# Causal attention, id-routed gating and router-chosen expert layers with layer norms

A Trainium2 kernel in raw Bass, and a series of changes to it. Each change is traced through the code, then its result is given.

The kernel is one block with a program per engine; PE, Vector, Activation, Pool and SP are ordered only by explicit semaphores. Attention runs 16 steps (4 batches by 4 groups of 4 heads) over fp16 high and low halves, with QT and KT in three rotating buffers and scores, values and projections in eight fixed PSUM banks. QT holds even heads in partitions 0 to 63 and odd heads in 64 to 127, with the other half zeroed, so that one matmul covers a head pair's KT block. After the output projection and the first layer norm, tokens are scattered by expert into 9 sorted tiles plus 2 dense ones, and a layer-two loop handles these 11 tiles with expert numbers that PE loads from `tile_i`. A router then picks experts for a third, weight-streamed layer whose rows Pool scatters to the output.

## The inputs

The reference program's inputs, by name, type and shape:

~~~text
x: float32 [4, 256, 256]
itok_BxS_13_99985: int32 [4, 256]
ctx_2048: float32 [4, 256, 256]
L0_attn_q_proj: float32 [256, 256]
L0_attn_k_proj: float32 [256, 256]
L0_attn_v_proj: float32 [256, 256]
L0_attn_o_proj: float32 [256, 256]
L0_ffn_Wr: float32 [256, 4]
L0_ffn_br: float32 [4]
L0_ffn_Wg: float32 [4, 256, 1024]
L0_ffn_Wu: float32 [4, 256, 1024]
L0_ffn_Wd: float32 [4, 1024, 256]
~~~

## The kernel

This version passes the check below. Parts that the changes do not touch are left out, as marked.

~~~python
from contextlib import ExitStack
import numpy as np
import concourse.bass as bass
import concourse.mybir as mybir
F32, F16, BF16, I32, U8 = (mybir.dt.float32, mybir.dt.float16, mybir.dt.bfloat16, mybir.dt.int32,
                          mybir.dt.uint8)
ALU, ACT, AX = mybir.AluOpType, mybir.ActivationFunctionType, mybir.AxisListType
P = 128
B, S, D = 4, 256, 256
H, DK = 16, 16
E, F = 4, 1024
T = B * S
NT = T // P
TB = S // P
NK = D // P
NF = F // P
NS = NT + E - 1
NA = NT - TB
NSA = NA + E - 1
DENSE_AT = (3, 6)
assert NSA + TB == NS and len(DENSE_AT) == TB
G = 4
NG = H // G
PAIRS = H // 2
STEPS = B * NG
AHEAD = NG + 1
EARLY = STEPS - AHEAD - 2
SLOT = 64
LAST_T, LAST_O = (7, 6), (4, 5)
HEAD = 32
RINGO = 6
VW = DK + 1
VROW = H * VW + HEAD - VW + 1
ROW = D + 2
VOCAB_PART = 12500 // E
W_SCALE = 256.0
EPS = 1e-5
NEG = -3.0e38
PAD_TOKEN = 4096.0
NOWHERE = 8192.0
LOGIT_LAG = 6
PARTS = ((0, 6), (6, NS))
PART_BANK = (6, 7)
AHEAD3 = 3
NR3 = (E - 1) * T + NS * P
CH = 1024
NCTX = E * NK * D // CH
EW = 2 * NK * F + NF * D
NCH = NCTX + E * EW // CH
RING = 4
LATE = 7
WINDOW = 3
WARM_START, WARM_GAP = 30, 8
DOWN = 2 * NK * F
def build(nc, x_tok, xT, ids, wqkvT, woT, ctxT, Wr, br, Wf, out):
    ctx = ExitStack()
    with ctx:
        def sb(name, shape, dt):
            return ctx.enter_context(nc.sbuf_tensor(name, shape, dt))
        def sem(name):
            return ctx.enter_context(nc.semaphore(name))
        wf_hi8 = sb("wf_hi", [P, 2 * E * EW], U8)
        wf_lo8 = sb("wf_lo", [P, 2 * E * EW], U8)
        wf_hi, wf_lo = wf_hi8[:, :].bitcast(F16), wf_lo8[:, :].bitcast(F16)
        ring = sb("ring", [P, RING * CH], F32)
# ... lines 66 to 116 left out
        ARENA = 73504
# ... lines 118 to 140 left out
        QT = [QT0, QT1, wf_hi[:, tail:tail + H * S].rearrange("p (h t) -> p h t", h=H)]
        KT = [KT0, KT1, wf_hi[:, tail + H * S:].rearrange("p (h t) -> p h t", h=PAIRS)]
        Vs = carve([NT, VROW], F32)
        Pf = [carve([3, G * P], F32) for _ in range(2)]
        OS = [carve([S], F32) for _ in range(RINGO)]
# ... lines 146 to 155 left out
        XS = carve([NS, ROW], F32)
# ... lines 157 to 181 left out
        def h_of(i):
            return first_hi[i % AHEAD3], first_lo[i % AHEAD3]
        ps = ctx.enter_context(nc.psum_tensor("ps", [P, 8, 512], F32))
        def ps16(k, rows=slice(0, P)):
            return ps[rows, k, :].bitcast(F16)
        sorted2 = nc.dram_tensor("sorted2", [NSA * P, ROW], F32, kind="Internal").ap()
        sorted3 = nc.dram_tensor("sorted3", [NR3, ROW], F32, kind="Internal").ap()
        in_ids, in_wo, in_xtok, in_r = (sem(n) for n in ("in_ids", "in_wo", "in_xtok", "in_r"))
        in_wqkv = [sem(f"in_wqkv{k}") for k in range(NK)]
        in_xT = [sem(f"in_xT{b}") for b in range(B)]
        in_ch = [sem(f"in_ch{r}") for r in range(RING)]
        in_late = [sem(f"in_late{r}") for r in range(LATE)]
        const_z, const_r, const_s, const_m, const_q2, row_z, fillrow = (sem(n) for n in (
            "const_z", "const_r", "const_s", "const_m", "const_q2", "row_z", "fillrow"))
        filled = sem("filled")
        w_hi, w_lo, x_hi, x_lo, c_hi, c_lo = (sem(n) for n in ("w_hi", "w_lo", "x_hi", "x_lo", "c_hi", "c_lo"))
        proj_qk, proj_v, qkv_hi, qkv_lo = (sem(n) for n in ("proj_qk", "proj_v", "qkv_hi", "qkv_lo"))
        kT_rdy, qT_rdy, kT_done, q_even, q_odd = (sem(n) for n in ("kT_rdy", "qT_rdy", "kT_done", "q_even", "q_odd"))
        s_rdy, maxed, mT_done, m_row = (sem(n) for n in (
            "s_rdy", "maxed", "mT_done", "m_row"))
        st_rdy, exped, av_rdy, o_sb, oS_rdy, o_norm = (sem(n) for n in (
            "st_rdy", "exped", "av_rdy", "o_sb", "oS_rdy", "o_norm"))
        oT_rdy, oT_hi, oT_lo, wo_rdy, res1, bn1, mv1, rs1, x1_rdy = (sem(n) for n in (
            "oT_rdy", "oT_hi", "oT_lo", "wo_rdy", "res1", "bn1", "mv1", "rs1", "x1_rdy"))
        link_v, link_g = sem("link_v"), sem("link_g")
        oh_rdy, cnt_rdy, cnt_sb, pos_rdy, tile_rdy = (sem(n) for n in ("oh_rdy", "cnt_rdy", "cnt_sb", "pos_rdy", "tile_rdy"))
        scat2, scat3 = sem("scat2"), sem("scat3")
        scat_out = [sem(f"scat_out{i}") for i in range(2)]
        ld2 = [sem(f"ld2_{i}") for i in range(NSA)]
        ld3 = [sem(f"ld3_{i}") for i in range(NS)]
        a2T, a2hi, a2lo, z_rdy, sg2, h2, h2T, h2hi, h2lo, y2, r2, bn2, mv2, rs2, x2_rdy, x2T_rdy, x2T_sb, lg_rdy = (
            sem(n) for n in ("a2T", "a2hi", "a2lo", "z_rdy", "sg2", "h2", "h2T", "h2hi", "h2lo", "y2", "r2", "bn2", "mv2",
# ... lines 214 to 221 left out
        def bank_qk(tt):
            return (0, 2, 3, 5)[tt] if tt < 2 * TB else 0
        def bank_v(tt):
            return (1, 7, 4, 6)[tt] if tt < 2 * TB else 7
        bank_kT, bank_qT = bank_qk, bank_v
        def back_bank(b, qt):
            return (4, 5)[qt] if b == B - 1 else (7, 0)[qt] if b == B - 2 else 7
        def out_bank(b):
            return 1 if b == B - 2 else 7
        def project_bank(b):
            return 2 if b == B - 2 else 7
        def project_at(b):
            return 3 if b < B - 1 else 2
        def v_heads(tt):
            return Vs[:, tt, 0:H * VW].rearrange("p (h c) -> p h c", h=H)
        def stacked_at(step):
            return 2 * TB + step // 2 if step % 2 == 0 and 2 * TB + step // 2 < NT else None
        def projected_at(step):
            return 2 * TB + (step + 1) // 2 if step % 2 == 1 and 2 * TB + (step + 1) // 2 < NT else None
        def chunk_dst(c, hi):
            if c < NCTX:
                return (ctx_hi if hi else ctx_lo)[:, c * CH:(c + 1) * CH]
            c -= NCTX
            return (wf_hi if hi else wf_lo)[:, c * CH:(c + 1) * CH]
        def chunk_src(c):
            return ring[:, (c % RING) * CH:(c % RING + 1) * CH]
# ... lines 248 to 252 left out
        ATT_LO = (0, 1, 1, 1, 1, 0, 1, 1, 1, 0, 1, 1, 0, 2, 0, 0)
        ATT_CHUNKS = sum(ATT_LO)
        RING_CHUNKS = NCH - LATE
        EC = EW // CH
        GU = 2 * NK * F // CH
        BETWEEN = 2 * TB
        ENDING = ((2,), (1, 1), (1, 1), (1, 1))
        assert len(ATT_LO) == STEPS and ATT_CHUNKS + BETWEEN + WINDOW + sum(map(sum, ENDING)) == NCH
        assert NCH - sum(map(sum, ENDING)) <= RING_CHUNKS < NCH - sum(map(sum, ENDING)) + RING
        CTX_AT = 8
        ORDER = [NCTX + e * EC + c for e in range(E) for c in range(GU)]
        ORDER = ORDER[:CTX_AT] + list(range(NCTX)) + ORDER[CTX_AT:]
        GATES = len(ORDER)
        ORDER += [NCTX + e * EC + c for e in range(E) for c in range(GU, EC)]
        assert sorted(ORDER) == list(range(NCH)) and ATT_CHUNKS <= CTX_AT + NCTX + (E - 2) * GU // 2
        def dense_before(i):
            return sum(at < i for at in DENSE_AT)
        def sorted_before(i):
            return i - dense_before(i)
        def dense_of(i):
            return dense_before(i) if i in DENSE_AT else None
        def sorted_of(i):
            return sorted_before(i) if i not in DENSE_AT else None
        def dense_h(j, e):
            return hh[:, e * D:(e + 1) * D]
        def staged(n):
            if n >= NCH - LATE:
                return late[n - (NCH - LATE)], in_late[n - (NCH - LATE)], 16
            r = n % RING
            return ring[:, r * CH:(r + 1) * CH], in_ch[r], 16 * (n // RING + 1)
        block = ctx.enter_context(nc.Block())
        @block.sync
        def _(sp):
# ... lines 286 to 314 left out
            def max_rows(b):
                sp.wait_ge(mT_done, b + 1)
                if b == 0:
                    sp.wait_ge(const_z, 1)
                    sp.wait_ge(const_q2, 2)
                row = 3 * DK
                rows = QT[b % 3][row:row + 1, :, :].rearrange("o h (t k r) -> o k (h t) r", t=TB, r=32)
                for k in range(4):
                    sp.dma_start(rows[:, k], mT[b % 2][32 * k:32 * (k + 1), :]).then_inc(m_row, 16)
            max_rows(0)
            n = used = 0
            for step in range(STEPS):
# ... lines 327 to 331 left out
                while n < min(used + RING, RING_CHUNKS):
                    load(n)
                    n += 1
            sp.wait_ge(scat2, 16 * NA)
            for i in range(NS):
                k = sorted_of(i)
# ... lines 338 to 349 left out
        def _(pool):
            g = nc.gpsimd
            links = [0]
            def link(ins):
                links[0] += 1
                ins.then_inc(link_g, 1)
                pool.wait_ge(link_g, links[0])
            g.iota(tiles[:, :], pattern=[[1, NS]], base=0, channel_multiplier=0,
                   allow_small_or_imprecise_dtypes=True)
# ... lines 359 to 382 left out
            g.memset(Vs[:, :, H * VW:VROW], 0.0)
            link(g.memset(maskS[:, :, :].bitcast(F32), 0.0))
            g.affine_select(out=identB[:, :], in_=identB[:, :], compare_op=ALU.not_equal, fill=1.0,
                            base=0, pattern=[[-1, P]], channel_multiplier=1)
            g.affine_select(out=maskS[:, :, :], in_=maskS[:, :, :], compare_op=ALU.is_ge, fill=NEG,
                            base=0, pattern=[[0, G], [-1, P]], channel_multiplier=1).then_inc(const_m, 1)
            g.memset(identF[:, :], 0.0)
            link(g.memset(maskT[:, :, :].bitcast(F32), 0.0))
            g.affine_select(out=identF[:, :], in_=identF[:, :], compare_op=ALU.not_equal, fill=1.0,
                            base=0, pattern=[[-1, P]], channel_multiplier=1)
            g.affine_select(out=maskT[:, :, :], in_=maskT[:, :, :], compare_op=ALU.is_ge, fill=NEG,
                            base=0, pattern=[[0, G], [1, P]], channel_multiplier=-1).then_inc(const_m, 1)
            pool.wait_ge(const_m, 2)
            link(g.memset(QT[0][SLOT:P, 0::2, :].bitcast(F32), 0.0))
            g.memset(QT[0][0:SLOT, 1::2, :].bitcast(F32), 0.0).then_inc(const_z, 1)
            pool.wait_ge(const_z, 1)
            link(g.memset(QT[2][SLOT:P, 0::2, :].bitcast(F32), 0.0))
            g.memset(QT[2][0:SLOT, 1::2, :].bitcast(F32), 0.0).then_inc(const_q2, 1)
            link(g.memset(QT[1][SLOT:P, 0::2, :].bitcast(F32), 0.0))
            g.memset(QT[1][0:SLOT, 1::2, :].bitcast(F32), 0.0).then_inc(const_q2, 1)
            pool.wait_ge(const_q2, 2)
            link(g.memset(fill[:, :], 0.0))
            g.memset(fill[:, D:D + 1], PAD_TOKEN).then_inc(fillrow, 1)
            g.memset(minus_half[:, :], -0.5)
            g.memset(X1[:, :, D + 1:D + 2], 0.0)
            link(g.iota(X1[:, :, D], pattern=[[P, NT]], base=0, channel_multiplier=1,
                        allow_small_or_imprecise_dtypes=True))
            def inv_std(var, n, out_sem):
                link(g.tensor_scalar(veps[:, 0:n], var, EPS, None, ALU.add))
                g.tensor_tensor(rstd[:, 0:n], veps[:, 0:n], minus_half[:, 0:n], ALU.pow).then_inc(out_sem, 1)
            def scatter2(b):
                for j in range(TB):
                    tt = TB * b + j
                    pool.wait_ge(x1_rdy, tt + 1)
                    g.indirect_dma_start(sorted2[:, :], bass.IndirectOffsetOnAxis(ap=pos_i[:, tt:tt + 1], axis=0),
                                         X1[:, tt, :], None, bounds_check=NSA * P - 1,
                                         oob_is_err=False).then_inc(scat2, 16)
            pool.wait_ge(st_rdy, 2 * NG)
            g.memset(QT[0][DK * 2:SLOT, 1::2, :].bitcast(F32), 0.0).then_inc(row_z, 1)
            pool.wait_ge(filled, 32)
            pool.wait_ge(pos_rdy, 1)
            for b in range(B - 1):
                pool.wait_ge(mv1, TB * (b + 1))
                inv_std(mv[:, :, 1], TB, rs1)
                if b == 1:
                    for j, at_ in enumerate(DENSE_AT):
                        g.tensor_copy(XS[:, at_, D:D + 2], X1[:, NA + j, D:D + 2]).then_inc(id_rdy, 1)
                scatter2(b)
            for j in range(TB):
                tt = NA + j
                pool.wait_ge(mv1, tt + 1)
                link(g.tensor_scalar(veps[:, j:j + 1], mv[:, j, 1:2], EPS, None, ALU.add))
                g.tensor_tensor(rstd[:, j:j + 1], veps[:, j:j + 1], minus_half[:, 0:1], ALU.pow).then_inc(rs1, 1)
            def inv_std2(i):
                pool.wait_ge(mv2, i + 1)
                link(g.tensor_scalar(veps[:, i % 2:i % 2 + 1], mv[:, i % 2, 1:2], EPS, None, ALU.add))
                g.tensor_tensor(rstd[:, i % 2:i % 2 + 1], veps[:, i % 2:i % 2 + 1], minus_half[:, 0:1],
                                ALU.pow).then_inc(rs2, 1)
            def scatter3(part, i):
                pool.wait_ge(pos_rdy, part + 2)
                pool.wait_ge(w_rdy, part + 1)
                g.indirect_dma_start(sorted3[:, :], bass.IndirectOffsetOnAxis(ap=pos_i[:, i:i + 1], axis=0),
                                     XS[:, i, :], None, bounds_check=NR3 - 1,
# ... lines 446 to 456 left out
            def back(i, p):
                pool.wait_ge(mv3, i + 1)
                g.tensor_scalar(veps[:, p:p + 1], mv[:, p, 1:2], EPS, None, ALU.add).then_inc(ve3, 1)
                pool.wait_ge(ve3, i + 1)
                g.tensor_tensor(rstd[:, p:p + 1], veps[:, p:p + 1], minus_half[:, 0:1], ALU.pow).then_inc(rs3, 1)
                pool.wait_ge(f3, i + 1)
                g.indirect_dma_start(out, bass.IndirectOffsetOnAxis(ap=out_i[:, p:p + 1], axis=0),
                                     fin[p], None, bounds_check=T - 1,
# ... lines 465 to 467 left out
            for i in range(2):
                pool.wait_ge(scat_out[i], 16 * ((NS + 1 - i) // 2))
        @block.scalar
        def _(act):
            a = nc.scalar
            def split_hi(n):
                src, arrived, value = staged(n)
                act.wait_ge(arrived, value)
                if ORDER[n] < NCTX:
                    act.wait_ge(proj_v, NT)
                a.activation(chunk_dst(ORDER[n], True), src, ACT.Copy, scale=W_SCALE).then_inc(c_hi, 1)
            def x_split(b):
                act.wait_ge(in_xT[b], 16)
                a.activation(xTv_hi[:, :, b * S:(b + 1) * S], xT_st[:, :, b * S:(b + 1) * S],
                             ACT.Copy).then_inc(x_hi, 1)
# ... lines 483 to 498 left out
            def value_copy(tt):
                act.wait_ge(proj_v, tt + 1)
                a.activation(v_heads(tt)[:, :, 0:DK],
                             ps[:, bank_v(tt), 0:D].rearrange("p (h c) -> p h c", h=H), ACT.Copy,
                             scale=1 / W_SCALE).then_inc(qkv_hi, 1)
# ... lines 504 to 522 left out
            def o_copy(n):
                act.wait_ge(av_rdy, n + 1)
                if n >= RINGO:
                    act.wait_ge(oS_rdy, TB * ((n - RINGO) // NG + 1))
                a.activation(OS[n % RINGO], ps[:, 6, 0:S], ACT.Copy).then_inc(o_sb, 1)
# ... lines 528 to 581 left out
            def exps_router(part):
                first, last = PARTS[part]
                act.wait_ge(lg_sb, part + 1)
                a.activation(ex[:, first:last, :], lg[:, first:last, :], ACT.Exp).then_inc(ex_rdy, 1)
# ... lines 586 to 683 left out
        def _(dve):
            v = nc.vector
            links = [0]
            def link(ins):
                links[0] += 1
                ins.then_inc(link_v, 1)
                dve.wait_ge(link_v, links[0])
# ... lines 691 to 695 left out
            def slot_tiles(which, n):
                link(v.tensor_tensor(over[:, :, :], run[:, :, n - 1:n].to_broadcast([P, E, NT]),
                                     steps[:, 0:NT].unsqueeze(1).to_broadcast([P, E, NT]), ALU.is_gt))
                link(v.reduce_sum(nt_e[:, :], over[:, :, :], AX.X))
                link(v.tensor_tensor_scan(end_e[:, :], reset[:, 0, 1:1 + E], nt_e[:, :], 0.0, ALU.mult, ALU.add))
                link(v.tensor_tensor(tile_ge[:, :, :], tiles[:, :].unsqueeze(2).to_broadcast([P, NS, E - 1]),
                                     end_e[:, 0:E - 1].unsqueeze(1).to_broadcast([P, NS, E - 1]), ALU.is_ge))
                link(v.reduce_sum(tile_e[:, :], tile_ge[:, :, :], AX.X))
                v.tensor_copy(tile_i[:, which, :], tile_e[:, :]).then_inc(tile_rdy, 1)
            def running():
                link(v.tensor_tensor_scan(run[:, :, :].rearrange("p e i -> p (e i)"),
                                          reset[:, :, :].rearrange("p e i -> p (e i)"),
                                          cnt[:, :, :].rearrange("p e i -> p (e i)"), 0.0, ALU.mult, ALU.add))
            def counts():
                dve.wait_ge(cnt_rdy, 1)
                v.tensor_copy(cum[:, 0:NA, :], ps[:, 7, 0:NA * E].rearrange("p (i e) -> p i e", e=E))
                v.tensor_copy(cnt[:, :, 0:NA], ps[:, 7, 256:256 + NA * E].rearrange("p (i e) -> p e i", e=E)
                              ).then_inc(cnt_sb, 1)
            def slots():
                link(v.tensor_tensor(base_e[:, :], end_e[:, :], nt_e[:, :], ALU.subtract))
                link(v.tensor_tensor(run[:, :, 0:NA], run[:, :, 0:NA], cnt[:, :, 0:NA], ALU.subtract))
                link(v.scalar_tensor_tensor(out=run[:, :, 0:NA], in0=base_e[:, :].unsqueeze(2).to_broadcast([P, E, NA]),
                                            scalar=float(P), in1=run[:, :, 0:NA], op0=ALU.mult, op1=ALU.add))
                link(v.tensor_tensor(where[:, 0:NA, :], cum[:, 0:NA, :],
                                     run[:, :, 0:NA].rearrange("p e i -> p i e"), ALU.add))
                link(v.tensor_tensor(where[:, 0:NA, :], where[:, 0:NA, :], oh[:, 0:NA, :], ALU.mult))
                link(v.reduce_sum(pos[:, 0:NA], where[:, 0:NA, :], AX.X))
                v.tensor_copy(pos_i[:, 0:NA], pos[:, 0:NA]).then_inc(pos_rdy, 1)
            def logits(part):
                r = slice(*PARTS[part])
# ... lines 726 to 733 left out
                v.tensor_tensor(lg[:, r, :], lg[:, r, :], top[:, r].unsqueeze(2).to_broadcast([P, n, E]),
                                ALU.subtract).then_inc(lg_sb, 1)
            def top_expert(part):
                r = slice(*PARTS[part])
# ... lines 738 to 745 left out
                v.tensor_tensor(oh[:, r, :], ohf[:, r, :], valid[:, r].unsqueeze(2).to_broadcast([P, n, E]),
                                ALU.mult).then_inc(oh_rdy, 1)
            def top_weight(part):
                r = slice(*PARTS[part])
# ... lines 750 to 752 left out
                link(v.reciprocal(top[:, r], top[:, r]))
                v.tensor_scalar(XS[:, r, D + 1], top[:, r], 1 / W_SCALE, None, ALU.mult).then_inc(w_rdy, 1)
            def places(part):
                first, last = PARTS[part]
                r, n = slice(first, last), last - first
                dve.wait_ge(cnt_rdy, part + 2)
                dve.wait_ge(scat2, 16 * NA)
                v.tensor_copy(cnt[:, :, r], ps[:, PART_BANK[part], 256:256 + n * E].rearrange("p (i e) -> p e i", e=E))
                link(v.tensor_tensor(cum[:, r, :], ps[:, PART_BANK[part], 0:n * E].rearrange("p (i e) -> p i e", e=E),
# ... lines 762 to 772 left out
                link(v.tensor_tensor(tile_ge[:, :, :], tile_ge[:, :, :],
                                     jump[:, 0:E - 1].unsqueeze(1).to_broadcast([P, NS, E - 1]), ALU.mult))
                link(v.reduce_sum(tile_row[:, :], tile_ge[:, :, :], AX.X))
                v.tensor_tensor(row_i[:, :], tile_row[:, :], steps[:, :], ALU.add).then_inc(row_rdy, 1)
            dve.wait_ge(in_ids, 16)
            v.memset(ge[:, 0, :], 1.0)
            v.memset(ge[:, E, :], 0.0)
            for e in range(1, E):
                ins = v.tensor_scalar(ge[:, e, :], ids_sb[:, :], float(e * VOCAB_PART), None, ALU.is_ge)
            link(ins)
            v.tensor_tensor(oh[:, 0:NA, :].rearrange("p i e -> p e i"), ge[:, 0:E, 0:NA], ge[:, 1:E + 1, 0:NA],
                            ALU.subtract).then_inc(oh_rdy, 1)
            counts()
            dve.wait_ge(cnt_sb, 1)
            running()
            slot_tiles(0, NA)
            def x_low(b):
                dve.wait_ge(x_hi, b + 1)
                t = slice(b * S, (b + 1) * S)
                v.tensor_tensor(xTv_lo[:, :, t], xT_st[:, :, t], xTv_hi[:, :, t], ALU.subtract).then_inc(x_lo, 1)
            x_low(0)
            for k in range(NK):
                dve.wait_ge(w_hi, k + 1)
                v.scalar_tensor_tensor(out=wqkv_lo[:, k], in0=wqkv_st[:, k], scalar=W_SCALE, in1=wqkv_hi[:, k],
                                       op0=ALU.mult, op1=ALU.subtract).then_inc(w_lo, 1)
            x_low(1)
            def proj_lo(tt):
                j = tt % 2
                qk = ps[:, bank_qk(tt), :].rearrange("p (s h c) -> p s h c", s=2, h=H)
                for lo, src, hi in ((
                        (Ks[j][:, :, 1, :], qk[:, 1], Ks[j][:, :, 0, :]),
                        (Qs[j][:, :, 2, :], qk[:, 0], Qs[j][:, :, 0, :]))):
                    dve.wait_ge(qkv_hi, 3 * tt + 2)
                    v.scalar_tensor_tensor(out=lo, in0=src, scalar=1 / W_SCALE, in1=hi,
                                           op0=ALU.mult, op1=ALU.subtract).then_inc(qkv_lo, 1)
            def stacks(tt):
                b, j = divmod(tt, TB)
                dve.wait_ge(kT_rdy, tt + 1)
                v.tensor_copy(KT[b % 3][:, :, j * P:(j + 1) * P],
                              ps16(bank_kT(tt)).rearrange("p (h t) -> p h t", h=PAIRS)).then_inc(kT_done, 1)
                dve.wait_ge(qT_rdy, tt + 1)
                v.tensor_copy(QT[b % 3][0:SLOT, 0::2, j * P:(j + 1) * P],
                              ps16(bank_qT(tt), slice(0, SLOT)).rearrange("p (h t) -> p h t", h=PAIRS)
                              ).then_inc(q_even, 1)
            def maxima(b, g, between=None):
                n = NG * b + g
                dst = Mn[b % 2].rearrange("p (h t) -> p t h", t=TB)[:, :, G * g:G * (g + 1)]
                if g == 0 and b >= 2:
                    dve.wait_ge(mT_done, b - 1)
                dve.wait_ge(s_rdy, 2 * n + 1)
                v.tensor_reduce(dst[:, 0], ps[:, 0, :].rearrange("p (a k) -> p a k", a=G),
                                AX.X, ALU.max, negate=True).then_inc(maxed, 1)
                if between is not None:
                    between()
                dve.wait_ge(s_rdy, 2 * n + 2)
                v.tensor_reduce(dst[:, 1],
                                ps[:, 1:3, :].rearrange("p c (a k) -> p a c k", a=G),
                                AX.XY, ALU.max, negate=True).then_inc(maxed, 1)
            def max_T(b):
                dve.wait_ge(maxed, 2 * NG * (b + 1))
                if b >= 2:
                    dve.wait_ge(m_row, 64 * (b - 1))
                v.transpose(mT[b % 2], Mn[b % 2]).then_inc(mT_done, 1)
            def outputs(b, qt):
                o = ps[:, back_bank(b, qt), :].rearrange("p (h c) -> p h c", c=HEAD)
# ... lines 838 to 841 left out
                v.tensor_tensor(On[:, qt, :].rearrange("p (h c) -> p h c", c=DK), o[:, :, 0:DK],
                                Or[:, qt, :].unsqueeze(2).to_broadcast([P, H, DK]), ALU.mult).then_inc(o_norm, 1)
            def o_lo(b):
                dve.wait_ge(oT_hi, b + 1)
                if b >= 1:
                    dve.wait_ge(wo_rdy, TB * b)
                v.tensor_tensor(OT_lo, ps[:, out_bank(b), :].rearrange("p (j k t) -> p j k t", j=TB, k=NK), OT_hi,
                                ALU.subtract).then_inc(oT_lo, 1)
            def residual(b):
                for j in range(TB):
# ... lines 852 to 854 left out
                    v.scalar_tensor_tensor(out=X1[:, tt, 0:D], in0=ps[:, project_bank(b), j * D:(j + 1) * D],
                                           scalar=1 / W_SCALE, in1=X1[:, tt, 0:D], op0=ALU.mult, op1=ALU.add).then_inc(res1, 1)
            def stats1(b):
                for j in range(TB):
# ... lines 859 to 867 left out
            def norm1(b):
                dve.wait_ge(rs1, b + 1)
                for j in range(TB):
                    tt = TB * b + j
                    dve.wait_ge(mv1, tt + 1)
                    v.tensor_scalar(X1[:, tt, 0:D], X1[:, tt, 0:D], mv[:, j, 0:1], rstd[:, j:j + 1],
                                    ALU.subtract, ALU.mult).then_inc(x1_rdy, 1)
            proj_lo(0)
            proj_lo(1)
            stacks(0)
            stacks(1)
            maxima(0, 0)
            proj_lo(2)
            maxima(0, 1)
            maxima(0, 2)
            maxima(0, 3)
            max_T(0)
            x_low(2)
            proj_lo(3)
            stacks(2)
            proj_lo(2 * TB)
            stacks(3)
            link(v.tensor_tensor(pick[:, :, :], ge[:, 0:E, NA:NT], ge[:, 1:E + 1, NA:NT], ALU.subtract))
            v.tensor_scalar(pick[:, :, :], pick[:, :, :], 1 / W_SCALE, None, ALU.mult).then_inc(pick_rdy, 1)
            slots()
            x_low(3)
            maxima(1, 0)
            dve.wait_ge(w_hi, NK + 1)
            v.scalar_tensor_tensor(out=wo_lo, in0=wo_st, scalar=W_SCALE, in1=wo_hi,
                                   op0=ALU.mult, op1=ALU.subtract).then_inc(w_lo, 1)
            n = 0
            for step in range(STEPS):
                b, g = divmod(step, NG)
                if step + AHEAD < STEPS and step != EARLY + 1:
                    if 1 <= b < B - 1 and g == 1:
                        maxima(*divmod(step + AHEAD, NG), between=lambda: outputs(b - 1, 0))
                    else:
# ... lines 905 to 941 left out
            for j in range(TB):
# ... lines 943 to 945 left out
                v.tensor_tensor(OT_lo[:, j], ps[:, LAST_T[j], 0:D].rearrange("p (k t) -> p k t", k=NK), OT_hi[:, j],
                                ALU.subtract).then_inc(oT_lo_last, 1)
            def last_residual(j):
                tt = NT - TB + j
                dve.wait_ge(wo_rdy, tt + 1)
                v.scalar_tensor_tensor(out=X1[:, tt, 0:D], in0=ps[:, LAST_O[j], 0:D], scalar=1 / W_SCALE,
                                       in1=X1[:, tt, 0:D], op0=ALU.mult, op1=ALU.add).then_inc(res1, 1)
                dve.wait_ge(res1, tt + 1)
                v.bn_stats(st[:, j, :], X1[:, tt, 0:D]).then_inc(bn1, 1)
            def last_mean(j):
                tt = NT - TB + j
                dve.wait_ge(bn1, tt + 1)
                v.bn_aggr(mv[:, j, :], st[:, j, :]).then_inc(mv1, 1)
            def last_norm(j):
                dve.wait_ge(rs1, B + j)
                v.tensor_scalar(XS[:, DENSE_AT[j], 0:D], X1[:, NA + j, 0:D], mv[:, j, 0:1], rstd[:, j:j + 1],
                                ALU.subtract, ALU.mult).then_inc(x1_rdy, 1)
            for j in range(TB):
                last_residual(j)
                last_mean(j)
            def dense_low(j, half):
                dve.wait_ge(bhhi, 2 * j + half + 1)
                v.tensor_tensor(h_lo[:, 4 * half:4 * half + 4], ps[:, (2, 7)[half], :].rearrange("p (k t) -> p k t", t=P),
                                h_hi[:, 4 * half:4 * half + 4], ALU.subtract).then_inc(bhlo, 1)
            inv = 1 / W_SCALE
            for s in range(NS + LOGIT_LAG):
# ... lines 972 to 1045 left out
            def x_lo3(i):
                dve.wait_ge(a3hi, i + 1)
                v.tensor_tensor(a_lo[i % 2], ps[:, 6, 0:D].rearrange("p (k t) -> p k t", k=NK),
                                a_hi[i % 2], ALU.subtract).then_inc(a3lo, 1)
# ... lines 1050 to 1082 left out
            def ending(i):
                statistics(i)
                finish(i)
# ... lines 1086 to 1113 left out
        def _(pe):
# ... lines 1115 to 1120 left out
            def three(dst, x_h, x_l, w_h, w_l, nk):
                for k in range(nk):
                    for m, (xs, ws) in enumerate(((x_h, w_h), (x_h, w_l), (x_l, w_h))):
                        last = t.matmul(dst, xs(k), ws(k), start=(k == 0 and m == 0), stop=(k == nk - 1 and m == 2))
                return last
            def keep_warm(n, moving, bank=6):
                for _ in range(n):
                    t.matmul(ps[:, bank, 0:moving.shape[-1]], ones[:, :], moving, start=True, stop=True)
# ... lines 1129 to 1131 left out
            def qkv(tt):
                tok = slice(tt * P, (tt + 1) * P)
                xh = lambda k: xTv_hi[:, k, tok]
                xl = lambda k: xTv_lo[:, k, tok]
                three(ps[:, bank_qk(tt), :], xh, xl, lambda k: wqkv_hi[:, k, 0:2 * D],
                      lambda k: wqkv_lo[:, k, 0:2 * D], NK).then_inc(proj_qk, 1)
                if tt < NT - 1:
                    value_product(tt)
# ... lines 1140 to 1150 left out
            def stack_T(tt):
                j = tt % 2
                pe.wait_ge(qkv_lo, 2 * tt + 2)
                pe.wait_ge(qkv_hi, 3 * tt + 3)
                for a in range(PAIRS):
                    last = t.transpose(ps16(bank_kT(tt))[:, a * P:(a + 1) * P],
                                       Ks[j][:, 2 * a:2 * a + 2].rearrange("p h s c -> p (h s c)"), identH[:, :])
                last.then_inc(kT_rdy, 1)
                for a in range(PAIRS):
                    last = t.transpose(ps16(bank_qT(tt))[:, a * P:(a + 1) * P],
                                       Qs[j][:, 2 * a:2 * a + 2].rearrange("p h s c -> p (h s c)"), identH[:, :])
                last.then_inc(qT_rdy, 1)
            def scores(b, g):
                n = NG * b + g
                q, k = QT[b % 3], KT[b % 3]
                step = n - AHEAD
                if step == -1:
                    pe.wait_ge(qkv_lo, 2 * 2 * TB + 2)
                elif step >= 1:
                    if stacked_at(step - 1) is not None:
                        pe.wait_ge(kT_done, stacked_at(step - 1) + 1)
                    elif projected_at(step - 1) is not None:
                        pe.wait_ge(qkv_lo, 2 * projected_at(step - 1) + 2)
                if g == 0:
                    pe.wait_ge(kT_done, TB * (b + 1))
                    pe.wait_ge(q_even, TB * (b + 1))
                    pe.wait_ge(q_odd, TB * (b + 1))
                    if b >= 3:
                        pe.wait_ge(row_z, 1)
                if n >= 1:
                    pe.wait_ge(maxed, 2 * n - 1)
                for bank, qt, kt in ((0, 0, 0), (1, 1, 0), (2, 1, 1)):
                    if bank == 1 and n >= 1:
                        pe.wait_ge(maxed, 2 * n)
                    diag = qt == kt
                    if diag:
                        t.matmul(ps[:, bank, :], identB[:, :], maskS[:, :, :].rearrange("p a k -> p (a k)"),
                                 start=True, stop=False)
                    for i in range(G):
                        h = G * g + i
                        last = t.matmul(ps[:, bank, i * P:(i + 1) * P], q[:, h, qt * P:(qt + 1) * P],
                                        k[:, h // 2, kt * P:(kt + 1) * P], start=not diag,
                                        stop=(not diag) or i == G - 1)
                    if bank != 1:
                        last.then_inc(s_rdy, 1)
            def scores_T(b, g):
                n = NG * b + g
                q, k = QT[b % 3], KT[b % 3]
                if g == 0:
                    pe.wait_ge(m_row, 64 * (b + 1))
                for bank, kt, qt in ((3, 0, 0), (4, 0, 1), (5, 1, 1)):
                    if n >= 1 and bank == 3:
# ... lines 1203 to 1216 left out
            def values(n):
                b, g = divmod(n, NG)
                pe.wait_ge(exped, 2 * n + 2)
                if n >= 1:
                    pe.wait_ge(o_sb, n)
                for kt in range(TB):
                    for i in range(G):
# ... lines 1224 to 1228 left out
            def out_S(b, qt):
                pe.wait_ge(o_sb, NG * (b + 1))
                if back_bank(b, qt) == 7:
                    if qt == 1:
                        pe.wait_ge(o_norm, TB * b + 1)
                    elif b == 0:
                        pe.wait_ge(q_even, NT - 1)
                        pe.wait_ge(q_odd, NT - 1)
                    else:
                        pe.wait_ge(res1, TB * b)
                elif b == B - 2:
                    pe.wait_ge(maxed, 2 * NG * B)
                for g in range(NG):
                    last = t.transpose(ps[:, back_bank(b, qt), g * P:(g + 1) * P],
# ... lines 1243 to 1249 left out
                                           On[:, j, k * P:(k + 1) * P], identF[:, :])
                last.then_inc(oT_rdy, 1)
            def out_project(b):
                pe.wait_ge(oT_lo, b + 1)
                if b == 0:
                    pe.wait_ge(w_lo, NK + 1)
                    pe.wait_ge(q_even, NT)
                    pe.wait_ge(q_odd, NT)
                for j in range(TB):
                    last = three(ps[:, project_bank(b), j * D:(j + 1) * D], lambda k: OT_hi[:, j, k], lambda k: OT_lo[:, j, k],
                                 lambda k: wo_hi[:, k], lambda k: wo_lo[:, k], NK)
                    last.then_inc(wo_rdy, 1)
            keep_warm(WARM_START // 2, before[:, :])
            pe.wait_ge(tile_rdy, 1)
            experts = []
            for k in range(NSA):
                experts.append(pe.value_load(tile_i[0:1, 0, k:k + 1], min_val=0, max_val=E - 1))
                keep_warm(WARM_START // 10, before[:, :])
            pe.wait_ge(x_lo, 1)
            pe.wait_ge(w_lo, NK)
            qkv(0)
            pe.wait_ge(cnt_sb, 1)
            qkv(1)
            stack_T(0)
            stack_T(1)
            pe.wait_ge(const_m, 1)
            pe.wait_ge(const_z, 1)
            scores(0, 0)
            pe.wait_ge(x_lo, 2)
            qkv(2)
            scores(0, 1)
            qkv(3)
            scores(0, 2)
            stack_T(2)
            scores(0, 3)
            pe.wait_ge(x_lo, 3)
            pe.wait_ge(maxed, 2 * NG - 1)
            qkv(2 * TB)
            stack_T(3)
            for step in range(STEPS):
                b, g = divmod(step, NG)
                if step == 0:
                    pe.wait_ge(const_m, 2)
                    pe.wait_ge(const_q2, 2)
                    for e in (kT_done, q_even, q_odd):
                        pe.wait_ge(e, 2 * TB)
                if step != 1:
                    scores_T(b, g)
                if b == B - 1 and g == 1:
                    out_S(b - 1, 0)
                    out_S(b - 1, 1)
                if b == B - 2 and g == 2:
# ... lines 1302 to 1323 left out
                if stacked_at(step) is not None:
                    pe.wait_ge(maxed, 2 * (step + AHEAD) + 1)
                    stack_T(stacked_at(step))
                if projected_at(step) is not None:
                    pe.wait_ge(x_lo, projected_at(step) // TB + 1)
                    pe.wait_ge(maxed, 2 * (step + AHEAD) + 1)
                    qkv(projected_at(step))
                if b == 1 and g == 1:
# ... lines 1332 to 1335 left out
            for j in range(TB):
                if j == 0:
                    pe.wait_ge(o_norm, TB * B - 1)
                    pe.wait_ge(res1, NT - TB)
                else:
                    pe.wait_ge(o_norm, TB * B)
                for k in range(NK):
                    last = t.transpose(ps[:, LAST_T[j], k * P:(k + 1) * P], On[:, j, k * P:(k + 1) * P], identF[:, :])
                last.then_inc(oT_last, 1)
            for j in range(TB):
                pe.wait_ge(oT_lo_last, j + 1)
                three(ps[:, LAST_O[j], 0:D], lambda k: OT_hi[:, j, k], lambda k: OT_lo[:, j, k],
                      lambda k: wo_hi[:, k], lambda k: wo_lo[:, k], NK).then_inc(wo_rdy, 1)
            def selected(w, k, expert):
                return w[:, bass.ds(expert * (NK * D) + k * D, D)]
            def every(w, half, k):
                return w[:, :].rearrange("p (e k d) -> p e k d", e=E, k=NK)[:, 2 * half:2 * half + 2, k, :]
            def dense_T(j, half):
                pe.wait_ge(bh, 2 * j + half + 1)
                for c in range(4):
                    rows = dense_h(j, 2 * half + c // NK)
                    last = t.transpose(ps[:, (2, 7)[half], c * P:(c + 1) * P], rows[:, (c % NK) * P:(c % NK + 1) * P],
                                       identF[:, :])
                last.then_inc(bhT, 1)
            for s in range(NS + LOGIT_LAG):
                if s < NS:
                    k = sorted_of(s)
                    if k is not None:
                        pe.wait_ge(ld2[k], 16)
                    else:
                        pe.wait_ge(x1_rdy, NA + dense_of(s) + 1)
                    if s >= 1:
                        pe.wait_ge(a2lo, s)
                    for k in range(NK):
                        last = t.transpose(ps[:, 0, k * P:(k + 1) * P], XS[:, s, k * P:(k + 1) * P], identF[:, :])
                    last.then_inc(a2T, 1)
                i = s - 1
                k, j = (sorted_of(i), dense_of(i)) if 0 <= i < NS else (None, None)
                if k is not None or j is not None:
                    pe.wait_ge(a2lo, i + 1)
                    if i == 0:
                        pe.wait_ge(c_lo, CTX_AT + NCTX)
                    elif dense_of(i - 1) is None:
                        pe.wait_ge(h2, sorted_before(i))
                    else:
                        pe.wait_ge(bh, 2 * dense_before(i) - 1)
                if k is not None:
                    three(ps[:, 1, 0:D], lambda k: a_hi[i % 2][:, k], lambda k: a_lo[i % 2][:, k],
                          lambda c: selected(ctx_hi, c, experts[k]), lambda c: selected(ctx_lo, c, experts[k]),
# ... lines 1385 to 1410 left out
                if i == 1:
                    pe.wait_ge(res1, NT)
                elif i >= 2 and i < NS:
                    pe.wait_ge(r2, i - 1)
# ... lines 1415 to 1446 left out
                for part, (first, last) in enumerate(PARTS[:-1]):
                    if s == last + LOGIT_LAG:
                        pe.wait_ge(oh_rdy, part + 2)
                        count(PART_BANK[part], first, last)
            pe.wait_ge(oh_rdy, len(PARTS) + 1)
            count(PART_BANK[-1], *PARTS[-1])
            def expert_of(i):
                e = pe.value_load(tile_i[0:1, 1, i:i + 1], min_val=0, max_val=E - 1)
                return pe.snap(e * (2 * EW))
            def weights(base, at_, n):
                cols = bass.ds(base + 2 * at_, 2 * n)
                return wf_hi8[:, cols].bitcast(F16), wf_lo8[:, cols].bitcast(F16)
            def addressed(pairs, stationary):
                for w in pairs:
                    for half in w:
                        pe.lower_ap(half, for_matmul_weights=stationary)
# ... lines 1463 to 1524 left out
def kernel(x, itok_BxS_13_99985, ctx_2048, L0_attn_q_proj, L0_attn_k_proj, L0_attn_v_proj, L0_attn_o_proj,
# ... lines 1526 to 1528 left out
    def chunked(w):
        w = np.asarray(w)
        return w.reshape(-1, P, w.shape[-1]).transpose(1, 0, 2)
# ... lines 1532 to 1550 left out
    args = [nc.dram_tensor(k, a.shape, mybir.dt.from_np(a.dtype), kind="ExternalInput").ap()
            for k, a in arrays.items()]
    out = nc.dram_tensor("out", (T, D), F32, kind="ExternalOutput").ap()
# ... lines 1554 to 1557 left out
~~~

## The check

Each version is built for the chip and then run in the instruction-level simulator with its race detector on. The run must end, and the outputs must be finite and agree with the reference within bounds. A version can fail by a data race (a PSUM bank conflict among them), a semaphore race, a deadlock, NaN or inf, wrong values, a read of memory that it has not written, or a refusal by the build. The simulator fills memory that was never written with NaN and refuses most reads of bytes that still belong to an earlier tile.

## Change 1, to the kernel above

~~~diff
--- before.py
+++ after.py
@@ -393,9 +393,6 @@
             g.affine_select(out=maskT[:, :, :], in_=maskT[:, :, :], compare_op=ALU.is_ge, fill=NEG,
                             base=0, pattern=[[0, G], [1, P]], channel_multiplier=-1).then_inc(const_m, 1)
             pool.wait_ge(const_m, 2)
-            link(g.memset(QT[0][SLOT:P, 0::2, :].bitcast(F32), 0.0))
-            g.memset(QT[0][0:SLOT, 1::2, :].bitcast(F32), 0.0).then_inc(const_z, 1)
-            pool.wait_ge(const_z, 1)
             link(g.memset(QT[2][SLOT:P, 0::2, :].bitcast(F32), 0.0))
             g.memset(QT[2][0:SLOT, 1::2, :].bitcast(F32), 0.0).then_inc(const_q2, 1)
             link(g.memset(QT[1][SLOT:P, 0::2, :].bitcast(F32), 0.0))
@@ -782,10 +779,8 @@
             link(ins)
             v.tensor_tensor(oh[:, 0:NA, :].rearrange("p i e -> p e i"), ge[:, 0:E, 0:NA], ge[:, 1:E + 1, 0:NA],
                             ALU.subtract).then_inc(oh_rdy, 1)
-            counts()
-            dve.wait_ge(cnt_sb, 1)
-            running()
-            slot_tiles(0, NA)
+            link(v.tensor_tensor(pick[:, :, :], ge[:, 0:E, NA:NT], ge[:, 1:E + 1, NA:NT], ALU.subtract))
+            v.tensor_scalar(pick[:, :, :], pick[:, :, :], 1 / W_SCALE, None, ALU.mult).then_inc(pick_rdy, 1)
             def x_low(b):
                 dve.wait_ge(x_hi, b + 1)
                 t = slice(b * S, (b + 1) * S)
@@ -795,7 +790,14 @@
                 dve.wait_ge(w_hi, k + 1)
                 v.scalar_tensor_tensor(out=wqkv_lo[:, k], in0=wqkv_st[:, k], scalar=W_SCALE, in1=wqkv_hi[:, k],
                                        op0=ALU.mult, op1=ALU.subtract).then_inc(w_lo, 1)
+            counts()
+            v.memset(QT[0][SLOT:P, 0::2, :].bitcast(F32), 0.0)
+            v.memset(QT[0][0:SLOT, 1::2, :].bitcast(F32), 0.0).then_inc(const_z, 1)
             x_low(1)
+            dve.wait_ge(cnt_sb, 1)
+            running()
+            slot_tiles(0, NA)
+            slots()
             def proj_lo(tt):
                 j = tt % 2
                 qk = ps[:, bank_qk(tt), :].rearrange("p (s h c) -> p s h c", s=2, h=H)
@@ -887,9 +889,6 @@
             stacks(2)
             proj_lo(2 * TB)
             stacks(3)
-            link(v.tensor_tensor(pick[:, :, :], ge[:, 0:E, NA:NT], ge[:, 1:E + 1, NA:NT], ALU.subtract))
-            v.tensor_scalar(pick[:, :, :], pick[:, :, :], 1 / W_SCALE, None, ALU.mult).then_inc(pick_rdy, 1)
-            slots()
             x_low(3)
             maxima(1, 0)
             dve.wait_ge(w_hi, NK + 1)
@@ -1259,12 +1258,7 @@
                     last = three(ps[:, project_bank(b), j * D:(j + 1) * D], lambda k: OT_hi[:, j, k], lambda k: OT_lo[:, j, k],
                                  lambda k: wo_hi[:, k], lambda k: wo_lo[:, k], NK)
                     last.then_inc(wo_rdy, 1)
-            keep_warm(WARM_START // 2, before[:, :])
-            pe.wait_ge(tile_rdy, 1)
-            experts = []
-            for k in range(NSA):
-                experts.append(pe.value_load(tile_i[0:1, 0, k:k + 1], min_val=0, max_val=E - 1))
-                keep_warm(WARM_START // 10, before[:, :])
+            keep_warm(WARM_START, before[:, :])
             pe.wait_ge(x_lo, 1)
             pe.wait_ge(w_lo, NK)
             qkv(0)
@@ -1273,7 +1267,6 @@
             stack_T(0)
             stack_T(1)
             pe.wait_ge(const_m, 1)
-            pe.wait_ge(const_z, 1)
             scores(0, 0)
             pe.wait_ge(x_lo, 2)
             qkv(2)
@@ -1282,10 +1275,17 @@
             scores(0, 2)
             stack_T(2)
             scores(0, 3)
+            experts = []
+            def expert_numbers(n):
+                for k in range(len(experts), n):
+                    experts.append(pe.value_load(tile_i[0:1, 0, k:k + 1], min_val=0, max_val=E - 1))
+            pe.wait_ge(tile_rdy, 1)
+            expert_numbers(4)
             pe.wait_ge(x_lo, 3)
             pe.wait_ge(maxed, 2 * NG - 1)
             qkv(2 * TB)
             stack_T(3)
+            expert_numbers(NSA)
             for step in range(STEPS):
                 b, g = divmod(step, NG)
                 if step == 0:
@@ -1346,6 +1346,8 @@
                 pe.wait_ge(oT_lo_last, j + 1)
                 three(ps[:, LAST_O[j], 0:D], lambda k: OT_hi[:, j, k], lambda k: OT_lo[:, j, k],
                       lambda k: wo_hi[:, k], lambda k: wo_lo[:, k], NK).then_inc(wo_rdy, 1)
+                pe.wait_ge(o_sb, STEPS)
+                keep_warm((4, WARM_GAP)[j], wf_hi[:, 0:512])
             def selected(w, k, expert):
                 return w[:, bass.ds(expert * (NK * D) + k * D, D)]
             def every(w, half, k):
@@ -1357,6 +1359,7 @@
                     last = t.transpose(ps[:, (2, 7)[half], c * P:(c + 1) * P], rows[:, (c % NK) * P:(c % NK + 1) * P],
                                        identF[:, :])
                 last.then_inc(bhT, 1)
+            expert_numbers(NSA)
             for s in range(NS + LOGIT_LAG):
                 if s < NS:
                     k = sorted_of(s)
~~~

The change moves the QT[0] zeroing from Pool to Vector, drops PE's const_z wait, reorders the routing arithmetic and PE's expert loads, and adds bank-6 warm-up matmuls after each last projection. Two things are to be checked: whether Vector's zeros reach QT[0] before scores(0, 0) reads it, and whether bank 6 holds nothing still to be read when each keep_warm writes it.

Vector's two QT[0] memsets stand after `counts()` and ahead of `proj_lo(0)`, `stacks(0)` and `stacks(1)`. `scores(0, 0)` waits for `q_even` at TB = 2, which only the copy in `stacks(1)` completes. The Trainium skill's PSUM page calls VectorE's queue strict FIFO, so the zeros come before that increment. The first place holds.

`LAST_T` is (7, 6): PE transposes `On` for j = 1 into bank 6 before the projection loop starts. Vector's subtract for j = 1 reads `ps[:, LAST_T[j], 0:D]` and raises `oT_lo_last` to 2; its operand `OT_hi[:, 1]` has to be taken from the same bank before that.

In the loop's first trip PE waits only for `oT_lo_last` at 1, then for `o_sb` at STEPS = 16. The latter counts the older reads by `o_copy`. Then `keep_warm((4, WARM_GAP)[j], wf_hi[:, 0:512])`, with its default `bank=6`, writes 512 columns four times. Nothing places the j = 1 reads of bank 6 before these writes, so they can collide and the transposed `On` is overwritten.

Verdict: it fails with a data race.

Result: the version failed with a data race.

~~~text
PsumBankConflict: PSUM bank conflict (core 0): PE WRITE(ps) and the earlier Activation READ(ps) both use PSUM bank 6, partitions 0-31, and nothing orders them: the earlier instruction is Activation instruction #103 and engine PE is only synchronized with Activation instructions through #102. Two engines may not access one 2048-byte PSUM bank within the same 32-partition quadrant at the same time, reads included and whether or not their bytes overlap (here partitions 0-127 on Activation and 0-127 on PE): the bank is one single-ported RAM per partition and the hardware does not arbitrate. On trn2 the NEFF runs to completion and NRT reports TRAINIUM_NC_ERROR_TYPE_PSUM_COLLISION (NRT_EXEC_COMPLETED_WITH_ERR, code 1004), a colliding read can return corrupted data and a colliding Activation or DVE write is mostly dropped; measured for every pairing of a PE write, an Activation read or write and a DVE read or write in one block, clean across quadrants and across banks. Order the two with a semaphore wait, or put them on different banks. (neuron-cc's scheduler fences such pairs, in a pass concourse does not run; Tile serializes the accesses to each PSUM bank.)
[cut]
~~~

## Change 2, to the kernel above

This one passes the check and is taken as given; some later changes start from it.

~~~diff
--- before.py
+++ after.py
@@ -393,9 +393,6 @@
             g.affine_select(out=maskT[:, :, :], in_=maskT[:, :, :], compare_op=ALU.is_ge, fill=NEG,
                             base=0, pattern=[[0, G], [1, P]], channel_multiplier=-1).then_inc(const_m, 1)
             pool.wait_ge(const_m, 2)
-            link(g.memset(QT[0][SLOT:P, 0::2, :].bitcast(F32), 0.0))
-            g.memset(QT[0][0:SLOT, 1::2, :].bitcast(F32), 0.0).then_inc(const_z, 1)
-            pool.wait_ge(const_z, 1)
             link(g.memset(QT[2][SLOT:P, 0::2, :].bitcast(F32), 0.0))
             g.memset(QT[2][0:SLOT, 1::2, :].bitcast(F32), 0.0).then_inc(const_q2, 1)
             link(g.memset(QT[1][SLOT:P, 0::2, :].bitcast(F32), 0.0))
@@ -782,10 +779,8 @@
             link(ins)
             v.tensor_tensor(oh[:, 0:NA, :].rearrange("p i e -> p e i"), ge[:, 0:E, 0:NA], ge[:, 1:E + 1, 0:NA],
                             ALU.subtract).then_inc(oh_rdy, 1)
-            counts()
-            dve.wait_ge(cnt_sb, 1)
-            running()
-            slot_tiles(0, NA)
+            link(v.tensor_tensor(pick[:, :, :], ge[:, 0:E, NA:NT], ge[:, 1:E + 1, NA:NT], ALU.subtract))
+            v.tensor_scalar(pick[:, :, :], pick[:, :, :], 1 / W_SCALE, None, ALU.mult).then_inc(pick_rdy, 1)
             def x_low(b):
                 dve.wait_ge(x_hi, b + 1)
                 t = slice(b * S, (b + 1) * S)
@@ -795,7 +790,14 @@
                 dve.wait_ge(w_hi, k + 1)
                 v.scalar_tensor_tensor(out=wqkv_lo[:, k], in0=wqkv_st[:, k], scalar=W_SCALE, in1=wqkv_hi[:, k],
                                        op0=ALU.mult, op1=ALU.subtract).then_inc(w_lo, 1)
+            counts()
+            v.memset(QT[0][SLOT:P, 0::2, :].bitcast(F32), 0.0)
+            v.memset(QT[0][0:SLOT, 1::2, :].bitcast(F32), 0.0).then_inc(const_z, 1)
             x_low(1)
+            dve.wait_ge(cnt_sb, 1)
+            running()
+            slot_tiles(0, NA)
+            slots()
             def proj_lo(tt):
                 j = tt % 2
                 qk = ps[:, bank_qk(tt), :].rearrange("p (s h c) -> p s h c", s=2, h=H)
@@ -887,9 +889,6 @@
             stacks(2)
             proj_lo(2 * TB)
             stacks(3)
-            link(v.tensor_tensor(pick[:, :, :], ge[:, 0:E, NA:NT], ge[:, 1:E + 1, NA:NT], ALU.subtract))
-            v.tensor_scalar(pick[:, :, :], pick[:, :, :], 1 / W_SCALE, None, ALU.mult).then_inc(pick_rdy, 1)
-            slots()
             x_low(3)
             maxima(1, 0)
             dve.wait_ge(w_hi, NK + 1)
@@ -1259,12 +1258,7 @@
                     last = three(ps[:, project_bank(b), j * D:(j + 1) * D], lambda k: OT_hi[:, j, k], lambda k: OT_lo[:, j, k],
                                  lambda k: wo_hi[:, k], lambda k: wo_lo[:, k], NK)
                     last.then_inc(wo_rdy, 1)
-            keep_warm(WARM_START // 2, before[:, :])
-            pe.wait_ge(tile_rdy, 1)
-            experts = []
-            for k in range(NSA):
-                experts.append(pe.value_load(tile_i[0:1, 0, k:k + 1], min_val=0, max_val=E - 1))
-                keep_warm(WARM_START // 10, before[:, :])
+            keep_warm(WARM_START, before[:, :])
             pe.wait_ge(x_lo, 1)
             pe.wait_ge(w_lo, NK)
             qkv(0)
@@ -1273,7 +1267,6 @@
             stack_T(0)
             stack_T(1)
             pe.wait_ge(const_m, 1)
-            pe.wait_ge(const_z, 1)
             scores(0, 0)
             pe.wait_ge(x_lo, 2)
             qkv(2)
@@ -1282,10 +1275,17 @@
             scores(0, 2)
             stack_T(2)
             scores(0, 3)
+            experts = []
+            def expert_numbers(n):
+                for k in range(len(experts), n):
+                    experts.append(pe.value_load(tile_i[0:1, 0, k:k + 1], min_val=0, max_val=E - 1))
+            pe.wait_ge(tile_rdy, 1)
+            expert_numbers(4)
             pe.wait_ge(x_lo, 3)
             pe.wait_ge(maxed, 2 * NG - 1)
             qkv(2 * TB)
             stack_T(3)
+            expert_numbers(NSA)
             for step in range(STEPS):
                 b, g = divmod(step, NG)
                 if step == 0:
@@ -1346,6 +1346,7 @@
                 pe.wait_ge(oT_lo_last, j + 1)
                 three(ps[:, LAST_O[j], 0:D], lambda k: OT_hi[:, j, k], lambda k: OT_lo[:, j, k],
                       lambda k: wo_hi[:, k], lambda k: wo_lo[:, k], NK).then_inc(wo_rdy, 1)
+            keep_warm(WARM_GAP, wf_hi[:, 0:512], bank=3)
             def selected(w, k, expert):
                 return w[:, bass.ds(expert * (NK * D) + k * D, D)]
             def every(w, half, k):
@@ -1357,6 +1358,7 @@
                     last = t.transpose(ps[:, (2, 7)[half], c * P:(c + 1) * P], rows[:, (c % NK) * P:(c % NK + 1) * P],
                                        identF[:, :])
                 last.then_inc(bhT, 1)
+            expert_numbers(NSA)
             for s in range(NS + LOGIT_LAG):
                 if s < NS:
                     k = sorted_of(s)
@@ -1369,6 +1371,8 @@
                     for k in range(NK):
                         last = t.transpose(ps[:, 0, k * P:(k + 1) * P], XS[:, s, k * P:(k + 1) * P], identF[:, :])
                     last.then_inc(a2T, 1)
+                    if s < 3:
+                        keep_warm((4, 2, 2)[s], wf_hi[:, 0:512], bank=6)
                 i = s - 1
                 k, j = (sorted_of(i), dense_of(i)) if 0 <= i < NS else (None, None)
                 if k is not None or j is not None:
~~~

## Change 3, on top of change 2

~~~diff
--- before.py
+++ after.py
@@ -393,6 +393,9 @@
             g.affine_select(out=maskT[:, :, :], in_=maskT[:, :, :], compare_op=ALU.is_ge, fill=NEG,
                             base=0, pattern=[[0, G], [1, P]], channel_multiplier=-1).then_inc(const_m, 1)
             pool.wait_ge(const_m, 2)
+            link(g.memset(QT[0][SLOT:P, 0::2, :].bitcast(F32), 0.0))
+            g.memset(QT[0][0:SLOT, 1::2, :].bitcast(F32), 0.0).then_inc(const_z, 1)
+            pool.wait_ge(const_z, 1)
             link(g.memset(QT[2][SLOT:P, 0::2, :].bitcast(F32), 0.0))
             g.memset(QT[2][0:SLOT, 1::2, :].bitcast(F32), 0.0).then_inc(const_q2, 1)
             link(g.memset(QT[1][SLOT:P, 0::2, :].bitcast(F32), 0.0))
@@ -779,8 +782,10 @@
             link(ins)
             v.tensor_tensor(oh[:, 0:NA, :].rearrange("p i e -> p e i"), ge[:, 0:E, 0:NA], ge[:, 1:E + 1, 0:NA],
                             ALU.subtract).then_inc(oh_rdy, 1)
-            link(v.tensor_tensor(pick[:, :, :], ge[:, 0:E, NA:NT], ge[:, 1:E + 1, NA:NT], ALU.subtract))
-            v.tensor_scalar(pick[:, :, :], pick[:, :, :], 1 / W_SCALE, None, ALU.mult).then_inc(pick_rdy, 1)
+            counts()
+            dve.wait_ge(cnt_sb, 1)
+            running()
+            slot_tiles(0, NA)
             def x_low(b):
                 dve.wait_ge(x_hi, b + 1)
                 t = slice(b * S, (b + 1) * S)
@@ -790,14 +795,7 @@
                 dve.wait_ge(w_hi, k + 1)
                 v.scalar_tensor_tensor(out=wqkv_lo[:, k], in0=wqkv_st[:, k], scalar=W_SCALE, in1=wqkv_hi[:, k],
                                        op0=ALU.mult, op1=ALU.subtract).then_inc(w_lo, 1)
-            counts()
-            v.memset(QT[0][SLOT:P, 0::2, :].bitcast(F32), 0.0)
-            v.memset(QT[0][0:SLOT, 1::2, :].bitcast(F32), 0.0).then_inc(const_z, 1)
             x_low(1)
-            dve.wait_ge(cnt_sb, 1)
-            running()
-            slot_tiles(0, NA)
-            slots()
             def proj_lo(tt):
                 j = tt % 2
                 qk = ps[:, bank_qk(tt), :].rearrange("p (s h c) -> p s h c", s=2, h=H)
@@ -889,6 +887,9 @@
             stacks(2)
             proj_lo(2 * TB)
             stacks(3)
+            link(v.tensor_tensor(pick[:, :, :], ge[:, 0:E, NA:NT], ge[:, 1:E + 1, NA:NT], ALU.subtract))
+            v.tensor_scalar(pick[:, :, :], pick[:, :, :], 1 / W_SCALE, None, ALU.mult).then_inc(pick_rdy, 1)
+            slots()
             x_low(3)
             maxima(1, 0)
             dve.wait_ge(w_hi, NK + 1)
@@ -1267,6 +1268,7 @@
             stack_T(0)
             stack_T(1)
             pe.wait_ge(const_m, 1)
+            pe.wait_ge(const_z, 1)
             scores(0, 0)
             pe.wait_ge(x_lo, 2)
             qkv(2)
@@ -1346,7 +1348,6 @@
                 pe.wait_ge(oT_lo_last, j + 1)
                 three(ps[:, LAST_O[j], 0:D], lambda k: OT_hi[:, j, k], lambda k: OT_lo[:, j, k],
                       lambda k: wo_hi[:, k], lambda k: wo_lo[:, k], NK).then_inc(wo_rdy, 1)
-            keep_warm(WARM_GAP, wf_hi[:, 0:512], bank=3)
             def selected(w, k, expert):
                 return w[:, bass.ds(expert * (NK * D) + k * D, D)]
             def every(w, half, k):
@@ -1358,7 +1359,6 @@
                     last = t.transpose(ps[:, (2, 7)[half], c * P:(c + 1) * P], rows[:, (c % NK) * P:(c % NK + 1) * P],
                                        identF[:, :])
                 last.then_inc(bhT, 1)
-            expert_numbers(NSA)
             for s in range(NS + LOGIT_LAG):
                 if s < NS:
                     k = sorted_of(s)
@@ -1371,8 +1371,6 @@
                     for k in range(NK):
                         last = t.transpose(ps[:, 0, k * P:(k + 1) * P], XS[:, s, k * P:(k + 1) * P], identF[:, :])
                     last.then_inc(a2T, 1)
-                    if s < 3:
-                        keep_warm((4, 2, 2)[s], wf_hi[:, 0:512], bank=6)
                 i = s - 1
                 k, j = (sorted_of(i), dense_of(i)) if 0 <= i < NS else (None, None)
                 if k is not None or j is not None:
~~~

The change returns the QT[0] zeroing to Pool with PE's const_z wait, restores Vector's earlier routing order, and removes the late warm-up matmuls and the last expert_numbers call. Two things are to be checked: whether the remaining expert_numbers calls load all NSA entries after tile_rdy, and whether Pool's const_z increment covers both QT[0] memsets before scores(0, 0) reads them.

`NSA` is NA + E - 1 = 6 + 3 = 9. `expert_numbers(n)` loads from `len(experts)` up to n, so after `pe.wait_ge(tile_rdy, 1)` the call with 4 loads k = 0 to 3, and the call after `stack_T(3)` loads 4 to 8. The removed call had the empty range 9 to 9. The loop's largest index is `sorted_of(10)` = 10 - 2 = 8.

`tile_rdy` comes from `slot_tiles(0, NA)`. PE passes `pe.wait_ge(cnt_sb, 1)` before `qkv(1)`, so `counts()` is over by then, and `running()` and `slot_tiles` wait only on Vector's own links. The list is full and no circle forms.

On Pool the first QT[0] memset is wrapped in `link`, which raises `link_g` and waits for it before the second memset is issued. The second carries `.then_inc(const_z, 1)`, so `const_z` at 1 means both are complete. PE's `pe.wait_ge(const_z, 1)` stands directly before `scores(0, 0)`, and `stacks` writes other rows and heads, `QT[b % 3][0:SLOT, 0::2, ...]`.

Verdict: it passes the check.

Result: the version passed the check.

## Change 4, to the kernel above

~~~diff
--- before.py
+++ after.py
@@ -1273,7 +1273,6 @@
             stack_T(0)
             stack_T(1)
             pe.wait_ge(const_m, 1)
-            pe.wait_ge(const_z, 1)
             scores(0, 0)
             pe.wait_ge(x_lo, 2)
             qkv(2)
~~~

The change deletes PE's wait on const_z before scores(0, 0), leaving Pool's QT[0] memsets and their increment in place. Two things are to be checked: whether the waits left on const_m, kT_done, q_even and q_odd order Pool's QT[0] zeros before scores(0, 0) reads them, and whether max_rows(0) still writes its row only after those zeros.

Pool raises `const_m` first at the `affine_select` on `maskS`. Then it builds `identF` and `maskT`, raises `const_m` again, waits for 2, and only then issues the two QT[0] memsets. PE's `pe.wait_ge(const_m, 1)` is met at `maskS`, ahead of both.

Inside `scores(0, 0)`, n = 0 and step = -AHEAD = -5, so neither the `step == -1` nor the `step >= 1` branch waits. With g = 0, PE waits for `kT_done`, `q_even` and `q_odd` at 2. `stacks` gives the first two after waiting on `kT_rdy` and `qT_rdy`, which are PE's own transposes; `q_odd` counts the odd heads' share of the same query tiles. These count copied data, not the zeros in `QT[0][SLOT:P, 0::2, :]` and `QT[0][0:SLOT, 1::2, :]`. The matmul for head 0 takes `q[:, h, ...]` over all 128 partitions, so it reads partitions 64 to 127 with nothing ordering it behind Pool's memset.

`max_rows(0)` keeps `sp.wait_ge(const_z, 1)`, so its row still follows the zeros. PE's read is the one that races.

Verdict: it fails with a data race.

Result: the version failed with a data race.

~~~text
RaceCondition: Single-core race (core 0)
READ(arena) without proper synchronization with prior op WRITE(arena) which is Pool instruction #35, but this READ is only synchronized with Pool instructions through #30.
Prior Instruction I-354 :  PL Memset wait:S[const_m]>=2 out=[dt.float32@arena_set+1182720:[[18376, 64], [256, 8], [1, 128]]] mode=Const constant=0  update:S[link_g]++1
Current Instruction I-2329 :  PE Matmult out=[dt.float32@ps_set:[[4096, 128], [1, 128]]] in=[dt.float16@arena_set+17408:[[36752, 128], [1, 128]], dt.float16@arena_set+13312:[[36752, 128], [1, 128]]] start_tensor_calc=False stop_tensor_calc=False tile_size=(128, 128) tile_position=(0, 0) 
~~~

## Change 5, on top of change 2

~~~diff
--- before.py
+++ after.py
@@ -1267,6 +1267,7 @@
             stack_T(0)
             stack_T(1)
             pe.wait_ge(const_m, 1)
+            pe.wait_ge(const_z, 1)
             scores(0, 0)
             pe.wait_ge(x_lo, 2)
             qkv(2)
@@ -1346,7 +1347,6 @@
                 pe.wait_ge(oT_lo_last, j + 1)
                 three(ps[:, LAST_O[j], 0:D], lambda k: OT_hi[:, j, k], lambda k: OT_lo[:, j, k],
                       lambda k: wo_hi[:, k], lambda k: wo_lo[:, k], NK).then_inc(wo_rdy, 1)
-            keep_warm(WARM_GAP, wf_hi[:, 0:512], bank=3)
             def selected(w, k, expert):
                 return w[:, bass.ds(expert * (NK * D) + k * D, D)]
             def every(w, half, k):
@@ -1371,8 +1371,6 @@
                     for k in range(NK):
                         last = t.transpose(ps[:, 0, k * P:(k + 1) * P], XS[:, s, k * P:(k + 1) * P], identF[:, :])
                     last.then_inc(a2T, 1)
-                    if s < 3:
-                        keep_warm((4, 2, 2)[s], wf_hi[:, 0:512], bank=6)
                 i = s - 1
                 k, j = (sorted_of(i), dense_of(i)) if 0 <= i < NS else (None, None)
                 if k is not None or j is not None:
~~~

The change makes PE wait for const_z, now incremented by Vector, before scores(0, 0), and removes the warm-up matmuls in banks 3 and 6. Two things are to be checked: whether Vector reaches the const_z increment without needing anything PE issues after that wait, and whether no later read or accumulation relies on what the removed keep_warm calls left in banks 3 and 6.

Vector raises `const_z` with the second QT[0] memset; the two memsets stand directly after `counts()` with no wait between. `counts()` needs `cnt_rdy` at 1 and ends by raising `cnt_sb`. PE passes `pe.wait_ge(cnt_sb, 1)` before `qkv(1)`, so when it reaches `pe.wait_ge(const_z, 1)` Vector is already past that dependency. PE has also run `stack_T(1)` by then, which needs `qkv_lo` at 4 from `proj_lo(0)` and `proj_lo(1)`, both later in Vector's program than the memsets. The new wait asks for nothing that PE issues after it, so no circle forms.

The removed calls are matmuls of `ones` with `wf_hi[:, 0:512]`, with `start=True, stop=True` and no `then_inc`, so no semaphore loses an increment. Their product is no operand of the computation. The printed reader `x_lo3` takes bank 6 only after `a3hi`, and `places(0)` only after `cnt_rdy` at 2. `three` opens each chain with `start` true. The kernel above, given as passing, has no such calls at these two places, so no value rests on them.

Verdict: it passes the check.

Result: the version passed the check.

## Change 6, on top of change 5

~~~diff
--- before.py
+++ after.py
@@ -1267,7 +1267,6 @@
             stack_T(0)
             stack_T(1)
             pe.wait_ge(const_m, 1)
-            pe.wait_ge(const_z, 1)
             scores(0, 0)
             pe.wait_ge(x_lo, 2)
             qkv(2)
@@ -1358,7 +1357,6 @@
                     last = t.transpose(ps[:, (2, 7)[half], c * P:(c + 1) * P], rows[:, (c % NK) * P:(c % NK + 1) * P],
                                        identF[:, :])
                 last.then_inc(bhT, 1)
-            expert_numbers(NSA)
             for s in range(NS + LOGIT_LAG):
                 if s < NS:
                     k = sorted_of(s)
~~~

The change removes PE's const_z wait before scores(0, 0) and the expert_numbers(NSA) call before the layer-two loop. Two things are to be checked: whether experts already holds all NSA values when that loop indexes it, and whether PE's q_even wait places both of Vector's QT[0] memsets before the matmuls of scores(0, 0).

`expert_numbers` extends `experts` from its current length to n. PE calls it with 4 after `pe.wait_ge(tile_rdy, 1)`, which loads k = 0 to 3, and with NSA = 9 after `stack_T(3)`, which loads k = 4 to 8. Both calls precede the 16 attention steps. The removed call would have run `range(9, 9)`. In the layer-two loop the index is `sorted_of`, whose largest value over 11 tiles with two dense ones is 8, so every index finds a loaded value.

Vector's program holds the two QT[0] memsets after `counts()`, then `x_low(1)`, the slot arithmetic, `proj_lo(0)`, `proj_lo(1)`, `stacks(0)` and `stacks(1)`. `q_even` gains one per `stacks` call, so it reaches 2 only with `stacks(1)`. `scores(0, 0)` has g = 0 and waits for `q_even` at TB * (0 + 1) = 2 before its first matmul. The Trainium skill's PSUM page calls VectorE's queue strict FIFO, so both memsets come before that increment. `max_rows(0)` still finds `const_z` raised by Vector.

Verdict: it passes the check.

Result: the version passed the check.
